# A change to a kernel

A Trainium2 kernel in raw Bass. Each change is traced through the code before it is run; then its result is given, and at the end why.

## The inputs

From the reference program:

~~~python
kernel_name = 'mk_adj_preln_d2_adj_r2_67c38e'
_drawn_inputs = setup_inputs
def setup_inputs(seed: int=0):
    np.random.seed(seed)
    _w = jnp.asarray
    def _rec_inputs():
        import jax
        import jax.numpy as jnp
        _gk = jax.random.key(seed)
        x = -0.006082 + 1.001 * jax.random.normal(jax.random.fold_in(_gk, 1), (8192, 64), jnp.float32)
        _w = (1.0 + jnp.arange(8192, dtype=jnp.float32)) ** (-0.5)
        _w = _w / _w.mean()
        _pij = jnp.clip(0.000244141 * _w[:, None] * _w[None, :], 0.0, 1.0)
        _a = jax.random.uniform(jax.random.fold_in(_gk, 2), (8192, 8192)) < _pij
        adj = _a.astype(jnp.int32)
        return (x, adj)
    x, adj = _rec_inputs()
    def _L0_gnn_setup():
        import jax, jax.numpy as jnp
        import numpy as np
        ALPHA = 0.2
        NEG_INF = -9000000000000000.0
        key = jax.random.key(seed)
        k1, k2, k3, k4 = jax.random.split(key, 4)
        N, F_IN, F_OUT = (512, 64, 64)
        h = jax.random.normal(k1, (N, F_IN), dtype=jnp.float32)
        adj = jax.random.randint(k2, (N, N), 0, 2, dtype=jnp.int32)
        lim_W = 1.414 * np.sqrt(6.0 / (F_IN + F_OUT))
        W = jax.random.uniform(k3, (F_IN, F_OUT), minval=-lim_W, maxval=lim_W, dtype=jnp.float32)
        lim_a = 1.414 * np.sqrt(6.0 / (2 * F_OUT + 1))
        a = jax.random.uniform(k4, (2 * F_OUT, 1), minval=-lim_a, maxval=lim_a, dtype=jnp.float32)
        return {'h': h, 'adj': adj, 'W': W, 'a': a}
    _L0_gnn_all = _L0_gnn_setup()
    _L0_gnn_in = {k: v for k, v in _L0_gnn_all.items() if k in ('W', 'a')}
    del _L0_gnn_all
    def _L1_gnn_setup():
        import jax, jax.numpy as jnp
        import numpy as np
        ALPHA = 0.2
        MASK_VAL = -9000000000000000.0
        key = jax.random.key(seed)
        k1, k2, k3 = jax.random.split(key, 3)
        N, D = (4096, 64)
        h = jax.random.normal(k1, (N, D), dtype=jnp.float32)
        adj = jax.random.randint(k2, (N, N), 0, 2, dtype=jnp.int32)
        a = jax.random.normal(k3, (2 * D, 1), dtype=jnp.float32) * (1.414 / np.sqrt(D))
        return {'h': h, 'adj': adj, 'a': a}
    _L1_gnn_all = _L1_gnn_setup()
    _L1_gnn_in = {k: v for k, v in _L1_gnn_all.items() if k in ('a',)}
    del _L1_gnn_all
    return {'x': x, 'adj': adj, 'L0_gnn_W': _L0_gnn_in['W'], 'L0_gnn_a': _L0_gnn_in['a'], 'L1_gnn_a': _L1_gnn_in['a']}
def setup_inputs(seed=0):
    import zlib
    import numpy as np
    out = dict(_drawn_inputs(seed))
    spreads = {}
    factors = {}
    for name, (base, spread) in spreads.items():
        noise = np.random.default_rng([zlib.crc32(name.encode()), seed]).standard_normal(out[name].shape)
        drawn = base * np.exp(spread * noise) if base else spread * noise
        out[name] = jnp.asarray(drawn.astype(out[name].dtype))
    for name, factor in factors.items():
        out[name] = (out[name] * factor).astype(out[name].dtype)
    return out
~~~

## The kernel

This version passes the check below. Parts that the changes do not touch are left out, as marked.

~~~python
import concourse.bass as bass
from concourse import mybir
from contextlib import ExitStack
F32 = mybir.dt.float32
F16 = mybir.dt.float16
I32 = mybir.dt.int32
U32 = mybir.dt.uint32
I16 = mybir.dt.int16
ALU = mybir.AluOpType
ACT = mybir.ActivationFunctionType
AX = mybir.AxisListType
P = 128
ALPHA = 0.2
# ... lines 14 to 16 left out
BITS = 16
# ... lines 18 to 20 left out
SEG = 4
RING = 4
HEAD_UNITS = [
# ... lines 24 to 27 left out
HEAD = len(HEAD_UNITS)
LEVELS0, LEVELS_HEAD, LEVELS_TAIL = 5, 4, 3
def units_of(t):
    return HEAD_UNITS[t] if t < HEAD else TAIL_UNITS
# ... lines 32 to 34 left out
    return sum(c for _, c in units_of(t))
# ... lines 36 to 39 left out
    for u, (_, c) in enumerate(units_of(t)):
# ... lines 41 to 45 left out
    return sum(r for r, _ in (units_of(t)[:-1] if t == 0 else units_of(t)))
# ... lines 47 to 56 left out
        self.static, self.t = t, i * RING + t
        self.par, self.ring = t % 2, t % RING
        self.pair = i * (RING // 2) + t // 2
        self.units, self.chunks, self.groups = units_of(t), chunks_of(t), groups_of(t)
        self.segments, self.levels = segments_of(t), levels_of(t)
# ... lines 62 to 64 left out
        self.segment = so_far(lambda k: len(segments_of(k)))
        self.group = so_far(groups_of)
        self.group_static = sum(groups_of(k) for k in range(t))
        self.ring_chunks = so_far(chunks_of, range(t % RING, t, RING), 1)
# ... lines 69 to 72 left out
class Window:
    def __init__(self, s, i, tiles):
        self.s, self.i, self.tiles = s, i, tiles
    def back(self, k):
        return Tile(self.s - k, self.i) if 0 <= self.s - k < self.tiles else None
def each_step(eng, tiles, lag, step, start=0):
    first = -(-(HEAD + lag) // RING) * RING
    for s in range(start, first):
        step(Window(s, 0, tiles))
    with eng.Fori(0, (tiles - first) // RING) as i:
        for s in range(first, first + RING):
            step(Window(s, i, tiles))
    for s in range(tiles, tiles + lag):
        step(Window(s, 0, tiles))
def gat_kernel(nc, x_d, adj_d, w_d, a0_d, a1_d, out_d):
    N, D = x_d.shape
    NT = N // P
# ... lines 90 to 100 left out
    R = D + 2
    RG = D + 1
    SZ = NT * D
    PIECES = 4
# ... lines 105 to 109 left out
    with ctx:
        def sb(name, shape, dt=F32):
            return ctx.enter_context(nc.sbuf_tensor(name, shape, dt))
# ... lines 113 to 116 left out
        def by_tile(ap, width=D):
            return ap.rearrange("p (t d) -> p t d", d=width)
        adj = [sb(f"adj{b}", [P, N], I32) for b in range(2)]
        signs = [sb(f"signs{b}", [P, HALF], F16) for b in range(2)]
        table = sb("table", [P, NT * R])
        table3 = by_tile(table[:, :], R)
# ... lines 123 to 125 left out
        agg3 = by_tile(agg[:, :])
        big_scores = agg[:, SZ - C0 * P:SZ]
        identity = sb("identity", [P, P])
        weights = sb("weights", [P, BITS * P], F16)
        before = sb("before", [P, P])
        halves, quarters = (sb(n, [P, len(HEAD_UNITS[0])]) for n in ("halves", "quarters"))
# ... lines 132 to 138 stand in the diff
        kept = sb("kept", [P, WORDS])
        found = sb("found", [P, 8 * word_rounds_of(0)])
# ... lines 141 to 161 left out
        index_all = sb("index_all", [P, NCH], U32)
        fault = sb("fault", [P, 4])
# ... lines 164 to 170 stand in the diff
        scores = [sb(f"scores{r}", [P, chunks_in(r, 1) * P]) for r in range(RING)]
        top = sb("top", [P, 8])
        shift = [sb(f"shift{b}", [P, 1]) for b in range(2)]
        den = sb("den", [P, RING])
        no_edge = sb("no_edge", [P, 2])
        rec = sb("rec", [P, 2])
        acc = sb("acc", [P, RING * D])
        acc3 = by_tile(acc[:, :])
        probsT = [sb(f"probsT{b}", [P, 512]) for b in range(2)]
        s1 = [sb(f"s1_{n}", [P, NT]) for n in range(2)]
        s1_slope = [sb(f"s1_slope{n}", [P, NT]) for n in range(2)]
# ... lines 182 to 188 left out
        h_sum = sb("h_sum", [P, 2 * D])
# ... lines 190 to 199 left out
        s2_row = adj[1][:, :].bitcast(F32)
        dense_scores = adj[0][:, :].bitcast(F32)
# ... lines 202 to 211 stand in the diff
        casts, packs, counted = sem("signs_made"), sem("halves_packed"), sem("edges_counted")
        summed, placed, edged = sem("starts_summed"), sem("places_made"), sem("edges_packed")
        indexed, firsts = sem("indices_made"), sem("firsts_copied")
        dve_t, dve_i, dve_f = sem("dve_take_step"), sem("dve_index_step"), sem("dve_fault_step")
        fault_made, fault_sum, flag_made = sem("fault_made"), sem("fault_summed"), sem("flag_made")
        gates = sem("gate")
# ... lines 218 to 222 left out
        h_mean, h_total, s1_made, out_pairs, out_in = (sem("h_mean_summed"), sem("h_mean_made"), sem("s1_slope_made"),
                                                       sem("out_pairs_made"), sem("out_stored"))
        pool_m = sem("reach_made")
        class Table:
            def __init__(self, n):
                def s(name):
                    return sem(f"{name}_t{n}")
                self.n, self.layer = n, {0: 0, 2: 0, 3: 1}[n]
                self.step, self.act, self.var, self.root, self.h = (
# ... lines 232 to 238 stand in the diff
                    self.signals.append(sem(f"{name}_{n}"))
# ... lines 240 to 246 stand in the diff
                    s("masked"), s("dve_score_step"), s("shifted"), s("probs_made"))
                self.turned, self.turned_copied, self.group_summed = (
                    s("turned"), s("turned_copied"), s("group_summed"))
                self.copied = s("sums_copied")
        class Dense:
            def __init__(self, n, spare=None):
                def s(name):
                    return spare.signals.pop() if spare else sem(f"dense_{name}_{n}")
# ... lines 255 to 259 left out
        first_table, dense_tables = Table(0), [Table(2), Table(3)]
        layers = [Attention(0), Attention(1)]
        dense_layers = [Dense(0, layers[1]), Dense(1)]
        block = ctx.enter_context(nc.Block())
        class Steps:
# ... lines 265 to 267 left out
            def inc(self, ins):
                self.n += 1
                ins.then_inc(self.s, 1)
# ... lines 271 to 279 left out
        def gate(eng):
            eng.sem_inc(gates, 1)
# ... lines 282 to 300 left out
        def _(sp):
# ... lines 302 to 317 left out
            def dense_loads(L, B):
                sp.wait_ge(B.rows, NT // 4)
                with nc.allow_non_contiguous_dma(reason="one column, on the dense path alone"):
                    rows_dma(sp, True, s2_d[L.n], table3[:, :, D:D + 1], L.s2)
                sp.wait_ge(L.s2, 32)
                sp.dma_start(s2_row, s2_d[L.n].rearrange("n one -> one n").to_broadcast((P, N))
                             ).then_inc(L.s2, 16)
# ... lines 325 to 328 left out
                with sp.Fori(0, TAIL) as i:
                    sp.wait_ge(L.done, i + HEAD)
# ... lines 331 to 338 left out
            def step(w):
                load_tile(w)
                if w.s == 2:
                    sp.wait_ge(first_table.rows, NT // 4)
# ... lines 343 to 347 left out
            with sp.If(dense < 1):
# ... lines 349 to 359 left out
                sp.wait_ge(out_in, NT // RING * 16)
# ... lines 361 to 376 left out
        def _(pool):
            G = nc.gpsimd
            def make_consts():
                G.memset(identity[:, :], 0.0).then_inc(consts, 1)
                G.memset(before[:, :], 1.0).then_inc(consts, 1)
                pool.wait_ge(consts, 2)
                G.affine_select(out=identity[:, :], in_=identity[:, :], compare_op=ALU.not_equal, fill=1.0,
                                base=0, pattern=[[-1, P]], channel_multiplier=1).then_inc(consts, 1)
                G.affine_select(out=before[:, :], in_=before[:, :], compare_op=ALU.is_gt, fill=0.0,
                                base=0, pattern=[[1, P]], channel_multiplier=-1).then_inc(consts, 1)
                G.iota(word_no[:, :], [[1, WORDS]], base=-OFFSET, channel_multiplier=0,
# ... lines 388 to 395 stand in the diff
                    pool.wait_ge(L.group_summed, cur.groups_until(RING))
                G.tensor_copy(index[cur.ring][:, 0:cur.chunks], col(index_all, cur.chunk, cur.chunks)
                              ).then_inc(L.index_copied, 1)
                pool.wait_ge(L.index_copied, cur.t + 1)
                gate(pool)
                for c in range(cur.chunks):
                    G.indirect_dma_start(
# ... lines 403 to 408 stand in the diff
                count, first, half, mid, far = (
                    col(a, cur.unit, n) for a in (count_all, first_all, half_count, middle, reach))
                pool.wait_ge(firsts, cur.t + 1)
                gate(pool)
                c(G.tensor_tensor(half, count, halves[:, 0:n], ALU.mult))
                c.inc(G.tensor_tensor(far, half, quarters[:, 0:n], ALU.subtract))
                c(G.tensor_tensor(mid, halves[:, 0:n], half, ALU.subtract))
                c.inc(G.tensor_tensor(mid, mid, first, ALU.subtract))
            def sums(a):
# ... lines 418 to 420 left out
                pool.wait_ge(layers[0].copied, a.t + 2)
# ... lines 422 to 426 left out
                G.tensor_tensor(by_tile(pair_a[:, :]), acc3[:, r:r + 2, :],
                                rec[:, :].unsqueeze(2).to_broadcast(wide), ALU.mult).then_inc(pool_1, 1)
# ... lines 429 to 434 left out
                G.tensor_scalar(pair_b[:, :], pair_a[:, :], 0.0, None, ALU.min).then_inc(neg_made, 1)
# ... lines 436 to 444 left out
            def normal(a):
# ... lines 446 to 448 left out
                mean, var = (aggr[a.ring // 2][:, :].rearrange("p (t v) -> p t v", v=2)[:, :, k] for k in range(2))
# ... lines 450 to 459 left out
                c(G.tensor_tensor(z, z, root, ALU.mult))
                c(G.tensor_tensor(by_tile(pair_h[:, :]), by_tile(pair_h[:, :]),
                                  z.unsqueeze(2).to_broadcast(wide), ALU.mult))
                c(G.tensor_scalar(pair_h[:, :], pair_h[:, :], 0.0, None, ALU.max))
                G.tensor_copy(table3[:, bass.ds(a.t, 2), 0:D], by_tile(pair_h[:, :])).then_inc(h_made, 1)
                c(G.tensor_tensor(h_sum[:, :], h_sum[:, :], pair_h[:, :], ALU.add))
# ... lines 466 to 475 stand in the diff
                    sums(w.back(7))
                if w.s % 2 == 0 and w.back(12):
                    normal(w.back(12))
# ... lines 479 to 484 stand in the diff
            pool.wait_ge(flag_made, 1)
            dense = pool.value_load(flag[0:1, 0:1], min_val=0, max_val=1)
            with pool.If(dense < 1):
                pool.wait_ge(pair_out, NT // 2 * 16)
                each_step(pool, NT, RING, step2)
        @block.scalar
        def _(act):
            A = nc.scalar
            def roots(B, k, n):
                at = slice(k * (NT // n), (k + 1) * (NT // n))
                act.wait_ge(B.var, k + 1)
                A.activation(stat[:, NT:2 * NT][:, at], stat[:, 0:NT][:, at], ACT.Ln, bias=eps[:, :]
                             ).then_inc(B.act, 1)
                act.wait_ge(B.act, k + 1)
                A.activation(stat[:, 2 * NT:3 * NT][:, at], stat[:, NT:2 * NT][:, at], ACT.Exp, scale=-0.5
                             ).then_inc(B.root, 1)
            def turn_weights(B):
                act.wait_ge(B.wT_ps, 1)
                A.copy(wT[:, :], sum_ps[0:D, 0:D]).then_inc(B.wT, 1)
                act.wait_ge(B.wa_ps, 1)
                A.copy(w_sb[:, D:R], sum_ps[0:D, 64:66]).then_inc(B.wa, 1)
            def make_table(B, quads):
                for q in quads:
                    act.wait_ge(B.hT_ps, q + 1)
                    if q >= 2:
                        act.wait_ge(B.rows_ps, q - 1)
                    A.copy(hT[q % 2][:, :], hT_ps[q % 2][0:D, :]).then_inc(B.hT, 1)
                    act.wait_ge(B.rows_ps, q + 1)
                    four = slice(4 * q, 4 * q + 4)
                    if B.layer == 0:
                        A.copy(table3[:, four, :], by_tile(rows_ps[q % 2][:, 0:4 * R], R)).then_inc(B.rows, 1)
                    else:
                        A.copy(table3[:, four, D:R], by_tile(rows_ps[q % 2][:, 0:8], 2)).then_inc(B.rows, 1)
            def mean(B):
                act.wait_ge(B.mean_ps, 1)
                A.copy(mean_row[B.layer][:, :], sum_ps[:, 0:D]).then_inc(B.mean, 1)
            def cast(cur, h):
                if h == 0:
                    act.wait_ge(adj_in[cur.par], cur.pair * 16 + 16)
                    if cur.static >= 2:
                        act.wait_ge(counted, cur.t - 1)
                if cur.static >= 1:
                    act.wait_ge(packs, cur.t * 2 - 1 + h)
                gate(act)
                A.activation(signs[h][:, :], adj[cur.par][:, h * HALF:(h + 1) * HALF], ACT.Sign,
                             accum_out=degree[cur.par][:, h:h + 1]).then_inc(casts, 1)
            def probs(L, t):
                act.wait_ge(L.shifted, t.t + 1)
                if t.static >= RING:
                    if L.n == 0:
                        act.wait_ge(recs, t.pair * 3 - 3)
                    else:
                        act.wait_ge(out_pairs, t.pair - 1)
                gate(act)
# ... lines 539 to 548 stand in the diff
                if t.static or k:
                    act.wait_ge(L.masked, g)
                act.wait_ge(L.s2_spread, g + 1)
                gate(act)
                A.activation(slope[:, 0:w], s2_ps[:, 0:w], ACT.Identity, bias=col(s1_slope[L.n], t.t),
                             scale=ALPHA).then_inc(L.slope_made, 1)
                A.activation(mask[:, 0:w], edge_no[:, KMAX + e0:KMAX + e0 + w], ACT.Abs,
                             bias=col(middle, t.unit + u)).then_inc(L.distance_made, 1)
            def copy_turned(L, t, k):
                chunks, buffer = place_of_group(t, k)
                n = len(chunks) * P
                act.wait_ge(L.turned, t.group + (k + 1))
                if t.group_static + k >= 2:
                    act.wait_ge(L.group_summed, t.group + k - 1)
# ... lines 563 to 588 stand in the diff
                    A.activation(pair_b[:, :], pair_b[:, :], ACT.Exp).then_inc(exp_made, 1)
                if w.s % 2 == 0 and w.back(12):
                    a = w.back(12)
                    root = root2[a.ring // 2][:, :]
# ... lines 593 to 595 left out
                    gate(act)
                    A.activation(root, aggr[a.ring // 2][:, :].rearrange("p (t v) -> p t v", v=2)[:, :, 1],
                                 ACT.Ln, bias=eps[:, :]).then_inc(act_r, 1)
                    act.wait_ge(act_r, a.pair + 1)
# ... lines 600 to 618 stand in the diff
                    gate(act)
                    A.activation(dense_scores, dense_scores, ACT.Exp, bias=shift[0][:, :],
                                 accum_out=den[:, 0:1]).then_inc(L.probs, 1)
# ... lines 622 to 641 stand in the diff
            with act.If(dense < 1):
                act.wait_ge(dots_made, NT // 2 * 4)
                A.mul(s1_slope[1][:, :], s1[1][:, :], ALPHA).then_inc(s1_made, 1)
# ... lines 645 to 651 stand in the diff
                    if L.n == 0:
                        turn_weights(B)
                    make_table(B, range(NT // 4))
                    mean(B)
                    dense_attend(L)
                    if L.n == 0:
                        act.wait_ge(L.neg, 1)
                        A.activation(exp_b, exp_b, ACT.Exp).then_inc(L.exp, 1)
        @block.vector
        def _(dve):
            V = nc.vector
            def make_consts():
                c = Steps(dve, dve_c)
                c.inc(V.memset(eps[:, :], EPS))
                c.inc(V.memset(mean_of[:, :], 1.0 / N))
                at = 0
                for t in range(HEAD):
                    for _, chunks in units_of(t):
                        c.inc(V.memset(room[:, at:at + 1], float(chunks * P)))
# ... lines 671 to 678 stand in the diff
                c.wait()
                return c.n
            def normalise(B, k, n, src3, centred3, square3, out3):
                at, m = slice(k * (NT // n), (k + 1) * (NT // n)), NT // n
                c = Steps(dve, B.step, 12 * k)
                var, _, y, z, mean = (stat[:, j * NT:(j + 1) * NT][:, at] for j in range(5))
# ... lines 685 to 691 left out
                V.tensor_scalar(var, var, 1.0 / D, None, ALU.mult).then_inc(B.var, 1)
# ... lines 693 to 703 left out
            def take(cur, between):
# ... lines 705 to 758 left out
                if cur.static >= 2:
                    dve.wait_ge(edged, cur.unit - len(units_of(cur.static - 1)))
# ... lines 761 to 773 left out
                V.scalar_tensor_tensor(out=col(missed, cur.t), in0=d[:, 0:1], scalar=d[:, 1:2],
                                       in1=found_n, op0=ALU.add, op1=ALU.subtract).then_inc(counted, 1)
                assert c.n == take_steps(cur.static), (cur.static, c.n, take_steps(cur.static))
            def index_of(t):
                dve.wait_ge(edged, t.unit + len(t.units))
                if t.static:
                    dve.wait_ge(indexed, t.t)
                n = t.chunks
                e = edges_ps[:, 0:2 * n].rearrange("p (c v) -> p c v", v=2)
                V.tensor_reduce(edge_f[:, 0:n], e, AX.X, ALU.add).then_inc(dve_i, 1)
# ... lines 784 to 799 left out
            def score(L, cur):
                sc = scores_of(cur)
                for k, (u, c0, e0, n) in enumerate(cur.segments):
# ... lines 803 to 809 left out
                    V.tensor_scalar(mask[:, 0:w], mask[:, 0:w], col(reach, cur.unit + u), MASKED,
                                    ALU.is_gt, ALU.mult).then_inc(L.dve, 1)
                    yield
                    if k == 0 and cur.static >= RING:
                        dve.wait_ge(L.turned, cur.groups_until(RING))
# ... lines 815 to 826 left out
                if len(cur.segments) > 1:
                    m = top[:, 7:8]
                    V.tensor_reduce(m, top[:, 0:len(cur.segments)], AX.X, ALU.max).then_inc(L.dve, 1)
                    yield
                    dve.wait_ge(L.dve, cur.score_step + score_steps(cur.static))
                if cur.static >= 2:
                    dve.wait_ge(L.probs, cur.t - 1)
                V.tensor_scalar(shift[cur.par][:, :], m, -1.0, None, ALU.mult).then_inc(L.shifted, 1)
                yield
            def copy_sum(L, t):
                dve.wait_ge(L.group_summed, t.group + t.groups)
                if L.n == 0 and t.static >= RING:
                    dve.wait_ge(neg_made, t.pair - 1)
                V.tensor_copy(acc3[:, t.ring:t.ring + 1, :], sum_ps[:, 0:D].unsqueeze(1)
                              ).then_inc(L.copied, 1)
            def reciprocals(L, a, s, base):
                d = den[:, a.ring:a.ring + 2]
                dve.wait_ge(L.probs, a.t + 2)
# ... lines 845 to 847 left out
                V.tensor_tensor(rec[:, :], d, no_edge[:, :], ALU.add).then_inc(s, 1)
# ... lines 849 to 852 left out
            def variance(a):
# ... lines 854 to 864 left out
                V.bn_aggr(aggr[a.ring // 2][:, 0:2], stats[:, 0:6]).then_inc(dve_v, 1)
                V.bn_aggr(aggr[a.ring // 2][:, 2:4], stats[:, 6:12]).then_inc(var_made, 1)
# ... lines 867 to 880 left out
            def others(w):
                L = layers[0]
                if w.back(3):
                    if w.s == 3:
                        dve.wait_ge(s1_made, 2)
# ... lines 886 to 895 left out
                if w.s % 2 and w.back(13):
# ... lines 897 to 903 stand in the diff
                for _ in pieces:
# ... lines 905 to 924 left out
            def finish(a):
                wide = (P, 2, D)
                c = Steps(dve, out_step, a.pair * 6)
                for _ in reciprocals(layers[1], a, out_step, a.pair * 6):
                    pass
                c.n = 3
                c.wait()
                c.inc(V.tensor_tensor(by_tile(pair_a[:, :]), acc3[:, a.ring:a.ring + 2, :],
                                      rec[:, :].unsqueeze(2).to_broadcast(wide), ALU.mult))
                c(V.tensor_tensor(by_tile(pair_b[:, :]), no_edge[:, :].unsqueeze(2).to_broadcast(wide),
                                  mean_row[1][:, :].unsqueeze(1).to_broadcast(wide), ALU.mult))
                c(V.tensor_tensor(pair_a[:, :], pair_a[:, :], pair_b[:, :], ALU.add))
                x = tiles_of(x3, a.t, 2)
                V.scalar_tensor_tensor(out=x, in0=by_tile(pair_a[:, :]), scalar=0.0, in1=x, op0=ALU.max,
                                       op1=ALU.add).then_inc(out_pairs, 1)
# ... lines 940 to 953 stand in the diff
                per_tile = 1 + 3 * (N // BLK) + 1 + 2
                with dve.Fori(0, NT) as i:
                    c = Steps(dve, L.dve, i * per_tile)
                    dve.wait_ge(L.adj, i * 16 + 16)
                    c(V.tensor_scalar(dense_scores, adj[0][:, :], 0.0, MASKED, ALU.is_le, ALU.mult))
# ... lines 959 to 972 left out
                    for q in range(NT // 4):
                        dve.wait_ge(L.turned, i * (NT // 4) + (q + 1))
                        V.tensor_copy(probsT[0][:, :], turned_ps[:, :]).then_inc(L.copied, 1)
                    dve.wait_ge(L.summed, i + 1)
# ... lines 977 to 993 left out
            for k in range(PIECES):
                normalise(first_table, k, PIECES, x3, agg3, table3[:, :, 0:D], agg3)
            each_step(dve, NT, 13, step)
            judge()
# ... lines 998 to 1008 stand in the diff
                    dense_divide(L, c)
# ... lines 1010 to 1020 left out
                    else:
                        dve.wait_ge(L.x_in, 16)
                        V.scalar_tensor_tensor(out=agg[:, :], in0=agg[:, :], scalar=0.0, in1=x_b,
                                               op0=ALU.max, op1=ALU.add).then_inc(L.x_out, 1)
        @block.tensor
        def _(pe):
            T = nc.tensor
            def turn_weights(B):
                T.transpose(sum_ps[0:D, 0:D], w_sb[:, 0:D], identity[0:D, 0:D]).then_inc(B.wT_ps, 1)
# ... lines 1030 to 1033 left out
            def make_table(B, quads, pieces):
                rhs, n = (w_sb[:, :], R) if B.layer == 0 else (a_sb[:, 2:4], 2)
                for q in quads:
                    pe.wait_ge(B.h, q * pieces // (NT // 4) + 1)
                    if q >= 2:
                        pe.wait_ge(B.hT, q - 1)
                    for k in range(4):
                        t = 4 * q + k
                        h = agg3[:, t, :] if B.layer == 0 else table3[:, t, 0:D]
                        last = T.transpose(hT_ps[q % 2][0:D, k * P:(k + 1) * P], h, identity[:, :])
                    last.then_inc(B.hT_ps, 1)
                    pe.wait_ge(B.hT, q + 1)
                    if q >= 2:
                        pe.wait_ge(B.rows, q - 1)
                    for k in range(4):
                        last = T.matmul(rows_ps[q % 2][:, n * k:n * k + n], hT[q % 2][:, k * P:(k + 1) * P],
# ... lines 1050 to 1060 stand in the diff
                    pe.wait_ge(counted, cur.t - 1)
                for b in range(BITS // 2):
                    bit = h * (BITS // 2) + b
                    last = T.matmul(packed[cur.par][:, :], weights[:, bit * P:(bit + 1) * P],
                                    signs[h][:, b * WORDS:(b + 1) * WORDS], start=(bit == 0),
                                    stop=(bit == BITS - 1))
                last.then_inc(packs, 1)
            def starts(t):
                pe.wait_ge(counted, t.t + 1)
                nu = len(t.units)
                T.matmul(starts_ps[:, 0:nu], before[:, :], col(count_all, t.unit, nu), start=True,
                         stop=True).then_inc(summed, 1)
            def pack_edges(t):
                slot, chunk = 0, 0
                for u, (r, chunks) in enumerate(t.units):
                    pe.wait_ge(placed, t.unit + (u + 1))
                    for c in range(chunks):
                        at = 2 * (chunk + c)
                        for k in range(8 * r):
                            src = 8 * r - k + c * P
                            last = T.matmul(edges_ps[:, at:at + 2], place[:, src:src + P],
                                            values[t.par][:, 2 * (slot + k):2 * (slot + k) + 2],
                                            start=(k == 0), stop=(k == 8 * r - 1))
# ... lines 1084 to 1106 stand in the diff
                if t.static or k:
                    pe.wait_ge(L.turned_copied, t.group + k)
                chunks, _ = place_of_group(t, k)
                sc = scores_of(t)
                for c in chunks:
                    last = T.transpose(turned_ps[:, (c % 4) * P:(c % 4 + 1) * P],
                                       sc[:, c * P:(c + 1) * P], identity[:, :])
                last.then_inc(L.turned, 1)
            def sum_rows(L, t):
                for k in range(t.groups):
                    if k:
                        turn_probs(L, t, k)
                    chunks, buffer = place_of_group(t, k)
                    pe.wait_ge(L.turned_copied, t.group + (k + 1))
                    if k == 0 and t.static:
                        pe.wait_ge(L.copied, t.t)
                    for c in chunks:
                        last = T.matmul(sum_ps[:, 0:D], buffer[:, (c % 4) * P:(c % 4 + 1) * P],
                                        rows[t.ring][:, c * RG:c * RG + D], start=(c == 0),
# ... lines 1126 to 1166 stand in the diff
                return sc[:, HEAD * P:N].rearrange("p (k t) -> p t k", t=TAIL)[:, c - HEAD, :]
            def dense_attend(L):
                with pe.Fori(0, NT) as i:
                    pe.wait_ge(L.probs, i + 1)
                    for q in range(NT // 4):
                        for k in range(4):
                            last = T.transpose(turned_ps[:, k * P:(k + 1) * P],
                                               chunk_of(dense_scores, 4 * q + k), identity[:, :])
                        last.then_inc(L.turned, 1)
                        pe.wait_ge(L.copied, i * (NT // 4) + (q + 1))
                        for k in range(4):
                            c = 4 * q + k
                            last = T.matmul(sum_ps[:, 0:D], probsT[0][:, k * P:(k + 1) * P],
                                            table3[:, c, 0:D], start=(c == 0), stop=(c == NT - 1))
                    last.then_inc(L.summed, 1)
            B = first_table
# ... lines 1183 to 1196 stand in the diff
                     ).then_inc(fault_sum, 1)
            pe.wait_ge(flag_made, 1)
            dense = pe.value_load(flag[0:1, 0:1], min_val=0, max_val=1)
            with pe.If(dense < 1):
                pe.wait_ge(pool_3, NT // 2 * 9)
                for k in range(2):
                    last = T.matmul(sum_ps[:, 0:D], mean_of[:, :], h_sum[:, k * D:(k + 1) * D],
# ... lines 1204 to 1210 stand in the diff
                        pe.wait_ge(B.h, 1)
                        turn_weights(B)
                    make_table(B, range(NT // 4), 1)
                    mean(B)
                    pe.wait_ge(B.mean, 1)
# ... lines 1216 to 1228 left out
~~~

## The check

Each version is built for the chip and then run in the instruction-level simulator with its race detector on. The run must end, and the outputs must be finite and agree with the reference within bounds. A version can fail by a data race, a semaphore race, a deadlock, NaN or inf, wrong values, a read of memory that it has not written, or a refusal by the build. The simulator fills memory that was never written with NaN and refuses most reads of bytes that still belong to an earlier tile.

## Change 1, to the kernel above

~~~diff
--- before.py
+++ after.py
@@ -132,7 +132,7 @@
         mean_of = sb("mean_of", [P, P])
         word_no = sb("word_no", [P, WORDS])
         edge_no = sb("edge_no", [P, KMAX + EMAX], I16)
-        select = sb("select", [SEG, SEG * P])
+        ones = sb("ones", [P, P])
         room = sb("room", [P, NU])
         eps = sb("eps", [P, 1])
         keys = sb("keys", [P, WORDS])
@@ -164,7 +164,7 @@
         flag = sb("flag", [1, 1], I32)
         index = [sb(f"index{r}", [P, chunks_in(r, 0)], U32) for r in range(RING)]
         rows = [sb(f"rows{r}", [P, chunks_in(r, 0) * RG]) for r in range(RING)]
-        s2T = sb("s2T", [SEG, P])
+        diagonal = sb("diagonal", [P, SEG * P])
         slope = sb("slope", [P, SEG * P])
         mask = sb("mask", [P, SEG * P])
         leaky = sb("leaky", [P, SEG * P])
@@ -202,10 +202,10 @@
         def ps(name, shape):
             return ctx.enter_context(nc.psum_tensor(name, shape, F32))
         packed = [ps(f"packed{b}", [P, WORDS]) for b in range(2)]
-        starts_ps, edges_ps, s2T_ps = ps("starts_ps", [P, 512]), ps("edges_ps", [P, 512]), ps("s2T_ps", [P, 512])
+        starts_ps, edges_ps, spare_ps = ps("starts_ps", [P, 512]), ps("edges_ps", [P, 512]), ps("spare_ps", [P, 512])
         s2_ps, turned_ps, sum_ps = ps("s2_ps", [P, 512]), ps("turned_ps", [P, 512]), ps("sum_ps", [P, 512])
-        hT_ps = [turned_ps, s2T_ps]
-        rows_ps = [s2_ps, edges_ps]
+        hT_ps = [turned_ps, spare_ps]
+        rows_ps = [s2_ps, sum_ps]
         consts, dve_c = sem("consts_made"), sem("dve_const_step")
         x_in, w_in, x_again = sem("x_in"), sem("w_in"), sem("x_again")
         adj_in = [sem(f"adj_in{b}") for b in range(2)]
@@ -232,7 +232,7 @@
                     s("dve_step"), s("act_step"), s("var_made"), s("root_made"), s("h_made"))
                 self.wT_ps, self.wT, self.wa_ps, self.wa = s("wT_ps"), s("wT"), s("wa_ps"), s("wa")
                 self.hT_ps, self.hT, self.rows_ps, self.rows = s("hT_ps"), s("hT"), s("rows_ps"), s("rows")
-                self.mean_ps, self.mean, self.stored = s("mean_ps"), s("mean"), s("stored")
+                self.summed, self.mean_ps, self.mean, self.stored = s("summed"), s("mean_ps"), s("mean"), s("stored")
         class Attention:
             def __init__(self, n):
                 def s(name):
@@ -240,7 +240,7 @@
                     return self.signals[-1]
                 self.n, self.signals = n, []
                 self.index_copied, self.rows_in = s("index_copied"), [s(f"rows_in{r}") for r in range(RING)]
-                self.s2T_turned, self.s2T_made, self.s2_spread = s("s2T_turned"), s("s2T_made"), s("s2_spread")
+                self.diagonal_made, self.s2_spread = s("diagonal_made"), s("s2_spread")
                 self.slope_made, self.distance_made, self.s2_read = (
                     s("slope_made"), s("distance_made"), s("s2_read"))
                 self.masked, self.dve, self.shifted, self.probs = (
@@ -388,8 +388,8 @@
                        allow_small_or_imprecise_dtypes=True).then_inc(consts, 1)
                 G.iota(edge_no[:, :], [[1, KMAX + EMAX]], base=-KMAX, channel_multiplier=0,
                        allow_small_or_imprecise_dtypes=True).then_inc(consts, 1)
-                G.memset(h_sum[:, :], 0.0).then_inc(consts, 1)
                 G.memset(halves[:, :], 0.5).then_inc(consts, 1)
+                G.memset(ones[:, :], 1.0).then_inc(consts, 1)
                 G.memset(quarters[:, :], 0.25).then_inc(consts, 1)
             def gather(L, cur):
                 if cur.static >= RING:
@@ -403,6 +403,17 @@
                         rows[cur.ring][:, c * RG:(c + 1) * RG], None, table_d[L.n],
                         bass.IndirectOffsetOnAxis(ap=index[cur.ring][:, c:c + 1], axis=0)
                     ).then_inc(L.rows_in[cur.ring], 16)
+            def diagonals(L, t):
+                pool.wait_ge(L.rows_in[t.ring], (t.ring_chunks + t.chunks) * 16)
+                gate(pool)
+                for k, (u, c0, e0, n) in enumerate(t.segments):
+                    if t.static or k:
+                        pool.wait_ge(L.s2_spread, t.segment + k)
+                        gate(pool)
+                    s2 = by_tile(rows[t.ring][:, c0 * RG:(c0 + n) * RG], RG)[:, :, D:D + 1]
+                    G.tensor_tensor(by_tile(diagonal[:, 0:n * P], P), s2.to_broadcast((P, n, P)),
+                                    identity[:, :].unsqueeze(1).to_broadcast((P, n, P)), ALU.mult
+                                    ).then_inc(L.diagonal_made, 1)
             def reach_of(cur):
                 n = len(cur.units)
                 c = Steps(pool, pool_m, cur.t * 4, gated=True)
@@ -466,10 +477,15 @@
             def step(w):
                 if w.back(1):
                     reach_of(w.back(1))
-                cur = w.back(2)
-                if cur:
-                    pool.wait_ge(indexed, cur.t + 1)
-                    gather(layers[0], cur)
+                if w.back(3):
+                    diagonals(layers[0], w.back(3))
+                if w.back(2):
+                    pool.wait_ge(indexed, w.back(2).t + 1)
+                    gather(layers[0], w.back(2))
+                if w.s == RING:
+                    pool.wait_ge(first_table.mean, 1)
+                    G.memset(h_sum[:, :], 0.0).then_inc(consts, 1)
+                    pool.wait_ge(consts, 10)
                 if w.s % 2 and w.back(9):
                     residual(w.back(9))
                 if w.s % 2 and w.back(7):
@@ -479,6 +495,8 @@
             def step2(w):
                 if w.back(0):
                     gather(layers[1], w.back(0))
+                if w.back(1):
+                    diagonals(layers[1], w.back(1))
             make_consts()
             pool.wait_ge(first_table.stored, 32)
             each_step(pool, NT, 13, step)
@@ -539,10 +557,6 @@
                 sc = scores_of(t)
                 A.activation(sc, sc, ACT.Exp, bias=shift[t.par][:, :],
                              accum_out=den[:, t.ring:t.ring + 1]).then_inc(L.probs, 1)
-            def copy_s2(L, t, k):
-                n = t.segments[k][3]
-                act.wait_ge(L.s2T_turned, t.segment + (k + 1))
-                A.copy(s2T[0:n, :], s2T_ps[0:n, 0:P]).then_inc(L.s2T_made, 1)
             def slopes(L, t, k):
                 u, c0, e0, n = t.segments[k]
                 g, w = t.segment + k, n * P
@@ -563,26 +577,35 @@
                 gate(act)
                 A.copy(buffer[:, 0:n], turned_ps[:, 0:n]).then_inc(L.turned_copied, 1)
             def step(w):
-                L = layers[0]
+                L, B = layers[0], first_table
                 cur, t3, t5 = w.back(0), w.back(3), w.back(5)
-                if cur and w.s:
+                if cur:
                     cast(cur, 0)
+                if t5:
+                    probs(L, t5)
+                if cur:
                     cast(cur, 1)
                 if t3:
                     act.wait_ge(pool_m, t3.t * 4 + 4)
                     gate(act)
-                    copy_s2(L, t3, 0)
                     slopes(L, t3, 0)
                 if t5:
-                    probs(L, t5)
                     copy_turned(L, t5, 0)
                 if t3:
                     for k in range(1, len(t3.segments)):
-                        copy_s2(L, t3, k)
                         slopes(L, t3, k)
                 if t5:
                     for k in range(1, t5.groups):
                         copy_turned(L, t5, k)
+                if w.s < 2:
+                    make_table(B, range(w.s * NT // 8, (w.s + 1) * NT // 8))
+                if w.s == 1:
+                    act.wait_ge(B.rows, NT // 4)
+                    A.mul(s1_slope[0][:, :], table3[:, :, D + 1], ALPHA).then_inc(s1_made, 1)
+                    A.copy(s1[0][:, :], table3[:, :, D + 1]).then_inc(s1_made, 1)
+                    act.wait_ge(s1_made, 2)
+                if w.s == 3:
+                    mean(B)
                 if w.s % 2 and w.back(9):
                     a = w.back(9)
                     act.wait_ge(neg_made, a.pair + 1)
@@ -600,19 +623,19 @@
                     A.activation(root, root, ACT.Exp, scale=-0.5).then_inc(root_made, 1)
             def step2(w):
                 L = layers[1]
-                cur, t1 = w.back(0), w.back(1)
-                if cur:
-                    copy_s2(L, cur, 0)
+                t1, t2 = w.back(1), w.back(2)
+                if t2:
+                    probs(L, t2)
                 if t1:
-                    probs(L, t1)
-                if cur:
-                    slopes(L, cur, 0)
-                    for k in range(1, len(cur.segments)):
-                        copy_s2(L, cur, k)
-                        slopes(L, cur, k)
+                    slopes(L, t1, 0)
+                if t2:
+                    copy_turned(L, t2, 0)
                 if t1:
-                    for k in range(t1.groups):
-                        copy_turned(L, t1, k)
+                    for k in range(1, len(t1.segments)):
+                        slopes(L, t1, k)
+                if t2:
+                    for k in range(1, t2.groups):
+                        copy_turned(L, t2, k)
             def dense_attend(L):
                 with act.Fori(0, NT) as i:
                     act.wait_ge(L.shifted, i + 1)
@@ -622,20 +645,9 @@
             act.preload_act_table_set("natural_log_exp_and_others")
             B = first_table
             act.wait_ge(dve_c, 1)
-            for k in range(PIECES // 2):
+            for k in range(PIECES):
                 roots(B, k, PIECES)
             turn_weights(B)
-            make_table(B, range(0, NT // 8))
-            first = Window(0, 0, NT).back(0)
-            cast(first, 0)
-            cast(first, 1)
-            for k in range(PIECES // 2, PIECES):
-                roots(B, k, PIECES)
-            make_table(B, range(NT // 8, NT // 4))
-            mean(B)
-            A.mul(s1_slope[0][:, :], table3[:, :, D + 1], ALPHA).then_inc(s1_made, 1)
-            A.copy(s1[0][:, :], table3[:, :, D + 1]).then_inc(s1_made, 1)
-            act.wait_ge(s1_made, 2)
             each_step(act, NT, 13, step)
             act.wait_ge(flag_made, 1)
             dense = act.value_load(flag[0:1, 0:1], min_val=0, max_val=1)
@@ -645,7 +657,7 @@
                 act.wait_ge(h_mean, 1)
                 A.copy(mean_row[1][:, :], sum_ps[:, 0:D]).then_inc(h_total, 1)
                 act.wait_ge(s1_made, 3)
-                each_step(act, NT, 1, step2)
+                each_step(act, NT, 2, step2)
             with act.If(dense > 0):
                 for L, B in zip(dense_layers, dense_tables):
                     roots(B, 0, 1)
@@ -671,8 +683,6 @@
                         at += 1
                 c.inc(V.memset(room[:, at:NU], float(TAIL_UNITS[0][1] * P)))
                 dve.wait_ge(consts, 9)
-                c.inc(V.tensor_copy(select[:, :].rearrange("k (c p) -> k c p", p=P),
-                                    identity[0:SEG, 0:SEG].unsqueeze(2).to_broadcast((SEG, SEG, P))))
                 for b in range(BITS):
                     c.inc(V.tensor_scalar(weights[:, b * P:(b + 1) * P], identity[:, :], float(1 << b),
                                           None, ALU.mult))
@@ -897,7 +907,13 @@
                     yield from dot(w.back(13))
                 if w.back(5):
                     copy_sum(L, w.back(5))
+            def sum_columns(B):
+                dve.wait_ge(B.rows, NT // 4)
+                V.tensor_reduce(h_sum[:, 0:D], table3[:, :, 0:D].rearrange("p t d -> p d t"), AX.X,
+                                ALU.add).then_inc(B.summed, 1)
             def step(w):
+                if w.s == 2:
+                    sum_columns(first_table)
                 pieces = others(w)
                 if w.back(0):
                     take(w.back(0), pieces)
@@ -940,14 +956,14 @@
                 dve.wait_ge(out_pairs, a.pair + 1)
             def step2(w):
                 L = layers[1]
-                if w.back(0):
-                    for _ in score(L, w.back(0)):
+                if w.back(1):
+                    for _ in score(L, w.back(1)):
                         pass
-                if w.back(1):
-                    copy_sum(L, w.back(1))
-                if w.s % 2 == 0 and w.back(2):
-                    dve.wait_ge(L.copied, w.back(2).t + 2)
-                    finish(w.back(2))
+                if w.back(2):
+                    copy_sum(L, w.back(2))
+                if w.s % 2 and w.back(3):
+                    dve.wait_ge(L.copied, w.back(3).t + 2)
+                    finish(w.back(3))
             def dense_attend(L):
                 BLK = SEG * P
                 dve.wait_ge(L.s2, 48)
@@ -998,11 +1014,12 @@
             dense = dve.value_load(flag[0:1, 0:1], min_val=0, max_val=1)
             with dve.If(dense < 1):
                 dve.wait_ge(h_total, 1)
-                each_step(dve, NT, 2, step2)
+                each_step(dve, NT, 3, step2)
             with dve.If(dense > 0):
                 dve.wait_ge(x_again, 32)
                 normalise(dense_tables[0], 0, 1, x3, by_tile(centred_b), by_tile(square_b), agg3)
                 for L, B in zip(dense_layers, dense_tables):
+                    sum_columns(B)
                     dve.wait_ge(B.mean, 1)
                     dense_attend(L)
                     c = Steps(dve, L.post)
@@ -1050,11 +1067,9 @@
                                         rhs, start=True, stop=True)
                     last.then_inc(B.rows_ps, 1)
             def mean(B):
-                pe.wait_ge(B.rows, NT // 4)
-                for t in range(NT):
-                    last = T.matmul(sum_ps[:, 0:D], mean_of[:, :], table3[:, t, 0:D], start=(t == 0),
-                                    stop=(t == NT - 1))
-                last.then_inc(B.mean_ps, 1)
+                pe.wait_ge(B.summed, 1)
+                T.matmul(sum_ps[:, 0:D], mean_of[:, :], h_sum[:, 0:D], start=True, stop=True
+                         ).then_inc(B.mean_ps, 1)
             def words_of(cur, h):
                 pe.wait_ge(casts, cur.t * 2 + (h + 1))
                 if h == 0 and cur.static >= 2:
@@ -1084,23 +1099,13 @@
                     last.then_inc(edged, 1)
                     slot += 8 * r
                     chunk += chunks
-            def turn_s2(L, t, k):
-                u, c0, e0, n = t.segments[k]
-                if k == 0:
-                    pe.wait_ge(L.rows_in[t.ring], (t.ring_chunks + t.chunks) * 16)
-                if t.static or k:
-                    pe.wait_ge(L.s2T_made, t.segment + k)
-                s2 = by_tile(rows[t.ring][:, c0 * RG:(c0 + n) * RG], RG)[:, :, D]
-                T.transpose(s2T_ps[0:n, 0:P], s2, identity[:, :]).then_inc(L.s2T_turned, 1)
             def spread_s2(L, t, k):
                 n = t.segments[k][3]
-                pe.wait_ge(L.s2T_made, t.segment + (k + 1))
                 if t.static or k:
                     pe.wait_ge(L.s2_read, t.segment + k)
-                for c in range(n):
-                    last = T.matmul(s2_ps[:, c * P:(c + 1) * P], select[0:n, c * P:(c + 1) * P],
-                                    s2T[0:n, :], start=True, stop=True)
-                last.then_inc(L.s2_spread, 1)
+                pe.wait_ge(L.diagonal_made, t.segment + (k + 1))
+                T.matmul(s2_ps[:, 0:n * P], ones[:, :], diagonal[:, 0:n * P], start=True, stop=True
+                         ).then_inc(L.s2_spread, 1)
             def turn_probs(L, t, k):
                 if k == 0:
                     pe.wait_ge(L.probs, t.t + 1)
@@ -1126,41 +1131,41 @@
                                         stop=(c == t.chunks - 1))
                     last.then_inc(L.group_summed, 1)
             def step(w):
-                L = layers[0]
+                L, B = layers[0], first_table
                 cur, t1, t3, t5 = (w.back(k) for k in (0, 1, 3, 5))
-                if cur and w.s:
+                if cur:
                     words_of(cur, 0)
                 if t1:
                     starts(t1)
-                if cur and w.s:
-                    words_of(cur, 1)
                 if t3:
-                    turn_s2(L, t3, 0)
                     spread_s2(L, t3, 0)
                 if t5:
                     turn_probs(L, t5, 0)
+                if cur:
+                    words_of(cur, 1)
                 if t1:
                     pack_edges(t1)
                 if t3:
                     for k in range(1, len(t3.segments)):
-                        turn_s2(L, t3, k)
                         spread_s2(L, t3, k)
                 if t5:
                     sum_rows(L, t5)
+                if w.s < 2:
+                    make_table(B, range(w.s * NT // 8, (w.s + 1) * NT // 8), PIECES)
+                if w.s == 3:
+                    mean(B)
             def step2(w):
                 L = layers[1]
-                cur, t1 = w.back(0), w.back(1)
-                if cur:
-                    turn_s2(L, cur, 0)
-                    spread_s2(L, cur, 0)
+                t1, t2 = w.back(1), w.back(2)
                 if t1:
-                    turn_probs(L, t1, 0)
-                if cur:
-                    for k in range(1, len(cur.segments)):
-                        turn_s2(L, cur, k)
-                        spread_s2(L, cur, k)
+                    spread_s2(L, t1, 0)
+                if t2:
+                    turn_probs(L, t2, 0)
                 if t1:
-                    sum_rows(L, t1)
+                    for k in range(1, len(t1.segments)):
+                        spread_s2(L, t1, k)
+                if t2:
+                    sum_rows(L, t2)
             def chunk_of(sc, c):
                 if c < HEAD:
                     return sc[:, c * P:(c + 1) * P]
@@ -1183,14 +1188,7 @@
             pe.wait_ge(consts, 9)
             pe.wait_ge(w_in, 6 * 16)
             turn_weights(B)
-            make_table(B, range(0, NT // 8), PIECES)
-            first = Window(0, 0, NT).back(0)
-            pe.wait_ge(dve_c, 3 + sum(len(units_of(t)) for t in range(HEAD)) + 1 + BITS)
-            words_of(first, 0)
-            words_of(first, 1)
-            make_table(B, range(NT // 8, NT // 4), PIECES)
-            mean(B)
-            pe.wait_ge(B.mean, 1)
+            pe.wait_ge(dve_c, 2 + sum(len(units_of(t)) for t in range(HEAD)) + 1 + BITS)
             each_step(pe, NT, 5, step)
             pe.wait_ge(fault_made, 1)
             T.matmul(edges_ps[0:1, 256:257], fault[:, 2:3], fault[:, 3:4], start=True, stop=True
@@ -1204,7 +1202,7 @@
                                     start=(k == 0), stop=(k == 1))
                 last.then_inc(h_mean, 1)
                 pe.wait_ge(h_total, 1)
-                each_step(pe, NT, 1, step2)
+                each_step(pe, NT, 2, step2)
             with pe.If(dense > 0):
                 for L, B in zip(dense_layers, dense_tables):
                     if L.n == 0:
~~~

### Trace

1. Hunks in order.
 - SBUF: `select` gives way to `ones` [P,P], and `s2T` to `diagonal` [P,512].
 - PSUM: `s2T_ps` becomes `spare_ps`; `rows_ps[1]` moves from `edges_ps` to `sum_ps`.
 - Semaphores: `Table.summed` is added; `s2T_turned` and `s2T_made` become `diagonal_made`.
 - Pool: the `h_sum` memset leaves `make_consts` and goes to step 4; `ones` is set there; `diagonals` is added to `step` and `step2`.
 - ACT: `copy_s2` goes, `probs` moves between the two casts, the table, s1 and mean work moves into steps 0, 1 and 3, all `roots` come first, and `step2` lags one more.
 - DVE: the `select` copy goes, `sum_columns` is added, and `step2` lags by 3.
 - PE: `mean` is one matmul, `spread_s2` is one matmul, and `step` is reordered with the table inside it.

2. Space. Per partition, `select` −2048, `ones` +512, `s2T` −512 and `diagonal` +2048 sum to zero. PSUM keeps the same tensors. Semaphores: three Tables gain one each and two Attentions lose one each, a net +1. `Dense(0, layers[1])` pops from a list one shorter. Its names are partly left out; the printed uses (s2, adj, done, dve, shifted, probs, turned, copied, summed, post, neg, exp, x_in, x_out) are 14, against 18 in the list. No refusal follows from the printed lines.

3. Constant counts. Pool increments `consts` for identity, before, two selects, two iotas, halves, ones and quarters: 9, which matches `consts, 9`. The tenth comes at step 4 with `pool.wait_ge(consts, 10)`. DVE drops the `select` step, and the PE wait falls from 3+… to 2+… (eps, mean_of, rooms, the last room, 16 weights). The two agree.

4. Is `diagonals` legal? All operands are SBUF, and GpSimd is barred from PSUM. Output, broadcast `s2` [P,n,1] and broadcast `identity` all have shape (P,n,P). `identity` is Pool-made; Pool waits `first_table.stored, 32`, which follows the table, which follows PE's `consts, 9`. The rows are covered by `rows_in`, with the same count PE used before. Reuse of `diagonal` waits `s2_spread, t.segment + k`, so the previous matmul has read it. The ring reuse of `rows` waits `group_summed`, which lies downstream of `diagonal_made`.

5. Does the new spread compute the same thing? `ones.T @ diagonal` gives, in column (c,p), the sum over k of s2[k,c]·identity[k,p], which is s2[p,c] on all partitions. The old select did that too. Width n·128 ≤ 512 fp32 fits one bank, and a start=True matmul overwrites. The write to `s2_ps` waits `s2_read`. For tile 0, `diagonal_made` chains back through gather, `stored` and all 16 `rows`, so ACT has finished reading `rows_ps[0]`.

6. `sum_ps` as `rows_ps[1]`. Odd quads write 264 columns. Quad 1 follows `B.hT` 2, which ACT issues after its `wa` copy on a strict FIFO; the remaining PE waits of `turn_weights` are left out. Quad 3 waits `B.rows` 2. `mean` waits `B.summed`, and DVE increments that after `B.rows` 16, so the last odd read is over. Moving off `edges_ps` matters because `pack_edges(0)` now runs at step 1, before quads 8 to 15.

7. The removed `pe.wait_ge(B.mean, 1)`: can `sum_rows(0)` at PE step 5 overwrite `sum_ps` while ACT still copies the mean? For tile 0 there is no `copied` wait. There is `turned_copied` 1, from an ACT instruction of step 5, after `mean(B)` in step 3. The Trainium skill calls ACT's queue strict FIFO, and that copy itself needs a later PE transpose. `probs(0)` and four casts also lie between. The order is closed through ACT.

8. `h_sum`: DVE writes columns 0:64 at step 2, PE reads at step 3 after `summed`, ACT increments `mean`, and Pool zeros all at step 4 after `first_table.mean`. `normal` first adds at step 12. Since `first` is at least 16 for lag 13, step 4 is static and runs once. The wait on `mean` also orders the later Pool writes into `table3` after DVE's column sum.

9. Startup cycle? After `make_consts`, Pool does nothing until `stored`. SP stores at its step 2 after `rows` 16. Rows 9 to 16 come at the end of PE and ACT step 1, after `starts(0)` and `pack_edges(0)`. `starts(0)` needs `counted` from DVE. `pack_edges(0)` needs `placed`, whose maker is left out; the Pool lines printed make only reach and middle, read by the mask path. DVE's step 2 wait on `rows` comes after its take of tile 1, whose words PE issues before that table half. `roots` for all four pieces follow DVE's `normalise` one by one, with no PE work needed in the printed lines.

10. Steady cycle at w=20: PE does words(20,0), starts(19), spread(17,0), turn_probs(15,0), words(20,1). So take(20) on DVE now waits behind Pool's `diagonals(17)`, which follows `reach_of(19)` and its wait `firsts, 20`. Does DVE copy firsts(19) before it blocks on packs of tile 20? That line is left out. PE gives `starts(19)` before the spread, so the input is there. In the old order copy_sum(15), in DVE's step 20, already needed sum_rows(15) behind pack_edges(19), hence placed(19) came no later than that piece. This does not fix its place against the packs wait. The cycle stays possible but unshown.

11. Other edges of w=20. `diagonals(17)` precedes `gather(18)`, so it does not depend on index(18). probs(15) needs shifted from DVE step 18 and `recs` 3·7−3=18, pairs 0 to 5. Pool's sums(pair 5) uses rec at step 17, so it is ready. cast(20,1) waits packs of the first half, which PE issues first. In a tile of more than one segment, diagonal segment 1 needs spread 0 only; segment 2 needs spread 1, after `pack_edges`.

12. `step2`: gather(w) waits sums of tile w−4, done at PE step w−2. Score, spread and slopes are at lag 1; probs and sums at lag 2; `finish` at odd w takes tile w−3 after `copied` of w−2, copied just before. The last pair, 62, finishes at s=65, inside lag 3. Accumulator slot t is rewritten at step t+2, after finish of t−4 at t−1. probs(t) waits `out_pairs, t.pair - 1`, reached earlier.

13. Weighing: no race, stale read or refusal was found. The riskiest new access is `diagonals` sharing one buffer and feeding `s2_ps`, closed by `pool.wait_ge(L.s2_spread, t.segment + k)` and `pe.wait_ge(L.diagonal_made, …)`. The residual risk is the deadlock of step 10, which rests on an unseen line. The forecast is a pass.

Verdict before the run: it passes the check (chance of passing: 68 in 100).

### Result

The version passed the check.

## Why change 1 passed

A near version failed with a data race:

~~~text
RaceCondition: Single-core race (core 0)
READ(table) without proper synchronization with prior op WRITE(table) which is Activation instruction #46, but this READ is only synchronized with Activation instructions through #45.
Prior Instruction I-2905 : ACT TensorCopy wait:S[rows_ps_t0]>=16 out=[dt.float32@table_set+3960:[[4224, 128], [1, 264]]] in=[dt.float32@sum_ps_set:[[512, 128], [1, 264]]]  update:S[rows_t0]++1
Current Instruction I-2906 : ACT Activation out=[dt.float32@s1_slope0_set:[[64, 128], [1, 64]]] in=[dt.float32@table_set+65:[[4224, 128], [66, 64]], 0, 0.2, 0] func=ActivationFunctionType.Identity  update:S[s1_slope_made]++1
~~~

From that version to this one:

~~~diff
--- before.py
+++ after.py
@@ -601,4 +601,5 @@
                     make_table(B, range(w.s * NT // 8, (w.s + 1) * NT // 8))
                 if w.s == 1:
+                    act.wait_ge(B.rows, NT // 4)
                     A.mul(s1_slope[0][:, :], table3[:, :, D + 1], ALPHA).then_inc(s1_made, 1)
                     A.copy(s1[0][:, :], table3[:, :, D + 1]).then_inc(s1_made, 1)
~~~

The likeliest break is ACT reading `table3` just after writing it. Change 1 moves `make_table` into ACT's `step`, so at `w.s == 1` the last `A.copy(table3[:, four, :], …).then_inc(B.rows, 1)` stands directly before `A.mul(s1_slope[0][:, :], table3[:, :, D + 1], ALPHA)`. The line that keeps it right is `act.wait_ge(B.rows, NT // 4)`, that is `rows_t0` at 16.

The near version lacks that one line. Its message names the pair: I-2905, the ACT copy from `sum_ps` into `table` (the last odd quad), and I-2906, the Activation writing `s1_slope0`, synchronized only through Activation instruction #45 and not #46.

The rule comes from the message: on ACT, same-engine issue order does not order a read after a write. The PSUM page calls the queue strict FIFO. The VectorE page measures a stale same-engine read on trn2, including a ScalarE accumulator output used as the next op's `scale`; a plain tensor read on ScalarE is not measured there.

In the kernel before the change, `mean(B)` stood between, and its `act.wait_ge(B.mean_ps, 1)` followed PE's `pe.wait_ge(B.rows, NT // 4)`, so ACT had already waited on something after all 16 copies. The change moves `mean` to step 3, which removes that protection.

The trace in hindsight. The forecast was right, but the trace never examined the moved s1 reads of `table3` or `act.wait_ge(B.rows, NT // 4)`; step 1 only lists "table, s1 and mean work". Step 6 closes the reuse of `sum_ps` by real waits, as do steps 4 and 5 for `diagonal` and `s2_ps`. Step 7 is right in its result: `turned_copied` 1 comes from a later ACT instruction, and `act.wait_ge(s1_made, 2)` is not what orders it. Step 2 rested partly on left-out `Dense` names, step 6 on left-out `turn_weights` waits, steps 9 and 10 on left-out DVE and Pool lines. The pass settles step 10's doubt in the simulator: no deadlock there. One clause of step 11 is false by the printed code: for `cast(20,1)` the wait `act.wait_ge(packs, cur.t * 2 - 1 + h)` asks for 40, which is the second half of tile 19, the last reader of `signs[1]`, and not the first half of tile 20, which would be 41. The conclusion stands, since PE issued that half a step earlier.

To carry over. When work is moved between two instructions of one engine, look for a read that now directly follows its own engine's write, and for the semaphore wait that the removed neighbour used to supply.
